# A change to a kernel

A Trainium2 kernel in raw Bass. Each change is traced through the code before it is run; then its result is given, and at the end why.

## The inputs

From the reference program:

~~~python
kernel_name = 'mk_adj_preln_d2_adj_r2_b048bf'
_drawn_inputs = setup_inputs
def setup_inputs(seed: int=0):
    np.random.seed(seed)
    _w = jnp.asarray
    def _rec_inputs():
        import jax
        import jax.numpy as jnp
        _gk = jax.random.key(seed)
        x = -0.0002928 + 1 * jax.random.normal(jax.random.fold_in(_gk, 1), (2048, 256), jnp.float32)
        _a = jax.random.bernoulli(jax.random.fold_in(_gk, 2), 0.000976562, (2048, 2048))
        _a = jnp.logical_or(_a, jnp.swapaxes(_a, -1, -2))
        _a = jnp.logical_or(_a, jnp.eye(2048, dtype=bool))
        _af = _a.astype(jnp.float32)
        _af = _af * jax.random.uniform(jax.random.fold_in(_gk, 3), (2048, 2048), jnp.float32, 0.05, 0.00012207)
        adj = _af
        return (x, adj)
    x, adj = _rec_inputs()
    def _L0_gnn_setup():
        import jax, jax.numpy as jnp
        import numpy as np
        N = 4096
        INPUT_DIM = 256
        HIDDEN_DIM = 128
        def gcn_layer(adj, x, w):
            return jax.nn.relu(adj @ (x @ w))
        key = jax.random.key(seed)
        ks = jax.random.split(key, 8)
        scale = 0.05
        X = jax.random.normal(ks[0], (N, INPUT_DIM), dtype=jnp.float32)
        adj_ = jax.random.uniform(ks[1], (N, N), dtype=jnp.float32) / N
        dims = [(INPUT_DIM, HIDDEN_DIM), (HIDDEN_DIM, HIDDEN_DIM), (HIDDEN_DIM, HIDDEN_DIM // 2), (HIDDEN_DIM // 2, HIDDEN_DIM), (HIDDEN_DIM, HIDDEN_DIM), (HIDDEN_DIM, INPUT_DIM)]
        Ws = [jax.random.normal(ks[2 + i], d, dtype=jnp.float32) * scale for i, d in enumerate(dims)]
        return {'X': X, 'adj_': adj_, 'W1': Ws[0], 'W2': Ws[1], 'W3': Ws[2], 'W4': Ws[3], 'W5': Ws[4], 'W6': Ws[5]}
    _L0_gnn_all = _L0_gnn_setup()
    _L0_gnn_in = {k: v for k, v in _L0_gnn_all.items() if k in ('W1', 'W2', 'W3', 'W4', 'W5', 'W6')}
    del _L0_gnn_all
    def _L1_gnn_setup():
        import jax, jax.numpy as jnp
        import numpy as np
        N = 4096
        IN_F = 256
        OUT_F = 256
        key = jax.random.key(seed)
        k1, k2, k3 = jax.random.split(key, 3)
        x = jax.random.normal(k1, (N, IN_F), dtype=jnp.float32)
        adj = jax.random.uniform(k2, (N, N), dtype=jnp.float32)
        W = jax.random.normal(k3, (IN_F, OUT_F), dtype=jnp.float32) * 0.1
        return {'x': x, 'adj': adj, 'W': W}
    _L1_gnn_all = _L1_gnn_setup()
    _L1_gnn_in = {k: v for k, v in _L1_gnn_all.items() if k in ('W',)}
    del _L1_gnn_all
    return {'x': x, 'adj': adj, 'L0_gnn_W1': _L0_gnn_in['W1'], 'L0_gnn_W2': _L0_gnn_in['W2'], 'L0_gnn_W3': _L0_gnn_in['W3'], 'L0_gnn_W4': _L0_gnn_in['W4'], 'L0_gnn_W5': _L0_gnn_in['W5'], 'L0_gnn_W6': _L0_gnn_in['W6'], 'L1_gnn_W': _L1_gnn_in['W']}
def setup_inputs(seed=0):
    import zlib
    import numpy as np
    out = dict(_drawn_inputs(seed))
    spreads = {}
    factors = {'L0_gnn_W1': 8.0,
     'L0_gnn_W2': 8.0,
     'L0_gnn_W3': 8.0,
     'L0_gnn_W4': 8.0,
     'L0_gnn_W5': 8.0,
     'L0_gnn_W6': 8.0}
    for name, (base, spread) in spreads.items():
        noise = np.random.default_rng([zlib.crc32(name.encode()), seed]).standard_normal(out[name].shape)
        drawn = base * np.exp(spread * noise) if base else spread * noise
        out[name] = jnp.asarray(drawn.astype(out[name].dtype))
    for name, factor in factors.items():
        out[name] = (out[name] * factor).astype(out[name].dtype)
    return out
~~~

## The kernel

This version passes the check below. Parts that the changes do not touch are left out, as marked.

~~~python
from contextlib import ExitStack
import concourse.bass as bass
from concourse import mybir
P = 128
F32 = mybir.dt.float32
F16 = mybir.dt.float16
BF16 = mybir.dt.bfloat16
I32 = mybir.dt.int32
ALU = mybir.AluOpType
ACT = mybir.ActivationFunctionType
AX = mybir.AxisListType
RMAX = bass.bass_isa.ReduceOp.max
EXPONENT = 0x7F800000
MIRROR = 0x7F000000
TINY = 1e-30
R_SLACK = 1.02
TO_HALF = 2.0 ** -14
EPS = 1e-5
W3_ROOM = 2.0 ** 10
T4_ROOM = 2.0 ** -6
W4_ROOM = 2.0 ** 5
W5_ROOM = 2.0 ** 13
ONE_BIT = 2.0 ** 23 + 1.0
def adjacency_net(nc, x, adj, adj_t, w1, w2, w3, w4, w5, w6, w7, out):
    N, D = x.shape
    NC = N // P
    H = w1.shape[1]
    Q = w3.shape[1]
    IT = 512
    G = N // IT
    CG = IT // P
    LN_BOUND = float(D) ** 0.5
# ... lines 33 to 35 left out
    with ExitStack() as ctx:
        def sb(name, shape, dt):
            return ctx.enter_context(nc.sbuf_tensor(name, shape, dt))
        def sem(name):
            return ctx.enter_context(nc.semaphore(name))
        at_hi = sb("at_hi", [P, NC, N], F16)
        at_lo = sb("at_lo", [P, NC, N], F16)
        ring = sb("ring", [P, CG, N], F32)
        xs = sb("xs", [P, NC, D], F32)
        z_hi = sb("z_hi", [P, 2, NC, P], F16)
        z_lo = sb("z_lo", [P, 2, NC, P], F16)
        wts = sb("wts", [P, 5 * P + Q], F32)
        w6s = sb("w6s", [P, D], F32)
        w7s = sb("w7s", [P, 2, D], F32)
        zT = sb("zT", [P, IT], F32)
        eye = sb("eye", [P, P], F32)
        eyeb = sb("eyeb", [P, P], BF16)
        onesb = sb("onesb", [P, P], BF16)
        tabrow = sb("tabrow", [P, N], BF16)
        eye2 = sb("eye2", [P, Q], F16)
        ones = sb("ones", [P, P], F32)
        stat = sb("stat", [P, CG, 6], F32)
        mv = sb("mv", [P, NC, 2], F32)
        var = sb("var", [P, NC], F32)
        half = sb("half", [P, NC], F32)
        rstd = sb("rstd", [P, NC], F32)
        nbias = sb("nbias", [P, NC], F32)
        rowsum = sb("rowsum", [P, NC], F32)
        colk = sb("colk", [P, NC], F32)
# ... lines 65 to 68 left out
        degree = sb("degree", [P, NC], F32)
        ainv = sb("ainv", [P, NC], F32)
        ascale = sb("ascale", [P, NC], F32)
        cnorm = sb("cnorm", [P, 8], F32)
        R = sb("R", [P, 1], F32)
        K = sb("K", [P, 8], F32)
# ... lines 75 to 104 left out
        spare = sb("spare", [P, CG], F32)
        W1 = wts[:, 0:2 * P].rearrange("p (h n) -> p h n", h=2)
        W2 = wts[:, 2 * P:3 * P]
        W3 = wts[:, 3 * P:3 * P + Q]
        W5 = wts[:, 3 * P + Q:4 * P + Q]
        W4 = wts[:, 4 * P + Q:5 * P + Q]
        def flat(t, i, dt):
            return t[:, i, :, :].rearrange("p c f -> p (c f)").bitcast(dt)
        h_c = [flat(t, 1, F32).rearrange("p (c f) -> p c f", c=CG) for t in (z_hi, z_lo)]
        z1_h = [flat(t, 0, F32).rearrange("p (c f) -> p c f", c=NC // 2) for t in (z_hi, z_lo)]
        abs_h = [flat(t, 1, BF16) for t in (z_hi, z_lo)]
        hT = at_hi[:, :, N - IT:N].bitcast(F32)
        diag = w7s[:, :, :].bitcast(BF16)
        absw = at_lo[:, NC - 1, 0:3 * P + Q].bitcast(BF16)
        slot3 = ring[:, 3, :].bitcast(F16)
        again = (ring[:, 0, :], ring[:, 2, :])
        w7_halves = slot3[:, 0:4 * D].rearrange("p (s h n) -> p s h n", s=2, h=2)
        w6_halves = slot3[:, 4 * D:6 * D].rearrange("p (s n) -> p s n", s=2)
        x6 = ring[:, 0, 0:CG * D].rearrange("p (c f) -> p c f", c=CG)
        pT = ring[:, 1, 0:IT]
        gsrc = (pT, zT[:, :])
        gT = slot3[:, 6 * D:6 * D + 4 * IT].rearrange("p (h s n) -> p h s n", h=2, s=2)
        tH = gT[:, 0]
        mH = gT[:, 1]
        w45_halves = slot3[:, 6 * D + 4 * IT:6 * D + 4 * IT + 4 * P].rearrange("p (w s n) -> p w s n", w=2, s=2)
# ... lines 130 to 134 left out
        def abs_of(c):
            if c in (NC - 4, NC - 3):
                return abs_h[c % 2]
            return at_lo[:, c + CG if c < NC - CG else 2 * NC - 3 - c, :].bitcast(BF16)
        def z1_of(c):
            return z1_h[c // (NC // 2)][:, c % (NC // 2), :]
        acc = ctx.enter_context(nc.psum_tensor("acc", [P, G * IT], F32))
        work = ctx.enter_context(nc.psum_tensor("work", [P, G, IT], F32))
        work01 = work[:, 0:2, :].rearrange("p b n -> p (b n)")
        work2 = work01.rearrange("p (c f) -> p c f", c=CG)
        last4 = [acc[:, 2 * IT:2 * IT + D], acc[:, 3 * IT:3 * IT + D], work[:, 2, 0:D], work[:, 3, 0:D]]
        pieces = ((0, 1), (1, 2), (2, 4), (4, 8), (8, 12), (12, 16))
        x_in = [sem(f"x_in{p}") for p in range(len(pieces) - 1)]
# ... lines 148 to 152 left out
        consts = sem("consts")
        eyes = sem("eyes")
        absw_done = sem("absw_done")
        norm_mm = sem("norm_mm")
# ... lines 157 to 159 left out
        ln_var = sem("ln_var")
        ln_pow = sem("ln_pow")
        ln_ready = sem("ln_ready")
        xm_done = sem("xm_done")
        hT_mm = sem("hT_mm")
        hT_done = sem("hT_done")
        z1_mm = sem("z1_mm")
        z1_ready = sem("z1_ready")
        l1_mm = sem("l1_mm")
        r_mm = sem("r_mm")
        red_done = sem("red_done")
        redm_done = sem("redm_done")
        diag_ready = sem("diag_ready")
        tab_mm = sem("tab_mm")
        tab_ready = sem("tab_ready")
        z_mm = sem("z_mm")
        z_act = sem("z_act")
        z_split = sem("z_split")
        abs_done = sem("abs_done")
        a_scale = sem("a_scale")
        a_hi = sem("a_hi")
        a_lo = sem("a_lo")
        acc_done = sem("acc_done")
        t_ready = sem("t_ready")
        z_scale = sem("z_scale")
        zmax_done = sem("zmax_done")
        gmax_done = sem("gmax_done")
# ... lines 187 to 210 left out
        W_LOADS = 5
        TAB_BANK = (0, 1, 0, 1)
        block = ctx.enter_context(nc.Block())
        @block.sync
        def _(sp):
            def load_x(p):
                a, b = (0, pieces[1][1]) if p == 0 else pieces[p + 1]
                sp.dma_start(xs[:, a:b, :], x_v[:, a:b, :]).then_inc(x_in[p], 16)
            def load_columns(c):
                sp.dma_start(ring[:, c % CG, :], adj_t[c * P:(c + 1) * P, :]).then_inc(row_in[c % CG], 16)
            load_x(0)
            sp.dma_start(W1, w1.rearrange("(h p) n -> p h n", p=P)).then_inc(w_first, 16)
            sp.dma_start(ring[:, 0, 0:N // 2], adj_t[0:P, 0:N // 2]).then_inc(left_in, 16)
            sp.dma_start(ring[:, 0, N // 2:N], adj_t[0:P, N // 2:N]).then_inc(row_in[0], 16)
            load_x(1)
            load_columns(1)
            load_x(2)
            load_columns(2)
            for dst, src in ((W2, w2), (W3, w3), (W5, w5), (W4[0:Q, :], w4), (W4[Q:P, :], w4)):
                sp.dma_start(dst, src).then_inc(w_in, 16)
            load_columns(3)
            load_x(3)
            load_x(4)
            sp.dma_start(w6s[:, :], w6).then_inc(w_late, 16)
            for c in range(CG, NC):
                sp.wait_ge(l1_mm, c - CG + 1)
                sp.wait_ge(a_lo, c - CG + 1)
                load_columns(c)
            sp.wait_ge(tab_mm, G)
            sp.dma_start(w7s[:, :, :], w7.rearrange("(h p) n -> p h n", p=P)).then_inc(w_late, 16)
            sp.wait_ge(acc_done, G)
            sp.wait_ge(a_lo, NC)
            for b in range(NC):
                if b >= 2:
                    sp.wait_ge(deg_row, b - 1)
                sp.dma_start(again[b % 2], adj[b * P:(b + 1) * P, :]).then_inc(again_in[b % 2], 16)
            stores = [CG * g for g in range(G)] + [NC - 2, NC - 1, NC]
            for c, d in zip(stores, stores[1:]):
                sp.wait_ge(o_done, d)
                sp.dma_start(out_v[:, c:d, :], xs[:, c:d, :]).then_inc(stored, 16)
            sp.wait_ge(stored, 16 * (len(stores) - 1))
        @block.gpsimd
        def _(pool):
            nc.gpsimd.memset(half[:, :], -0.5).then_inc(consts, 1)
            nc.gpsimd.memset(ones[:, :], 1.0).then_inc(consts, 1)
            nc.gpsimd.memset(eye[:, :], 0.0).then_inc(pool_step, 1)
            pool.wait_ge(pool_step, 1)
            nc.gpsimd.affine_select(out=eye[:, :], in_=eye[:, :], compare_op=ALU.not_equal, fill=1.0, base=0,
                                    pattern=[[-1, P]], channel_multiplier=1).then_inc(consts, 1)
            nc.gpsimd.memset(mirror[:, :], MIRROR).then_inc(consts, 1)
            pool.wait_ge(consts, 4)
            pool_steps = [1]
            def pool_then(ins):
                pool_steps[0] += 1
                ins.then_inc(pool_step, 1)
                pool.wait_ge(pool_step, pool_steps[0])
            def deviations(p):
                a, b = pieces[p]
                pool.wait_ge(ln_var, p + 1)
                nc.gpsimd.tensor_tensor(rstd[:, a:b], var[:, a:b], half[:, a:b], ALU.pow).then_inc(ln_pow, 1)
            def column_scale(c):
                c = slice(c, c + 1)
                pool.wait_ge(abs_done, c.stop)
                nc.gpsimd.tensor_scalar(colz[:, c], rowsum[:, c], TINY, TO_HALF, ALU.max, ALU.mult)
                pool_then(nc.gpsimd.tensor_scalar(colk[:, c], rowsum[:, c], TINY, TO_HALF * ONE_BIT, ALU.max, ALU.mult))
                pool_then(nc.gpsimd.tensor_tensor(colz[:, c], colk[:, c], colz[:, c], ALU.subtract))
                pool_then(nc.gpsimd.tensor_tensor(ainv[:, c], colk[:, c], colz[:, c], ALU.subtract))
                nc.gpsimd.tensor_tensor(ascale[:, c].bitcast(I32), mirror[:, :], ainv[:, c].bitcast(I32),
                                        ALU.subtract).then_inc(a_scale, 1)
            deviations(0)
            deviations(1)
# ... lines 282 to 307 left out
        def _(act):
            def hT_copy(p):
                a, b = pieces[p]
                act.wait_ge(hT_mm, p + 1)
                nc.scalar.activation(hT[:, a:b, :], work01[:, 0:(b - a) * D].rearrange("p (c f) -> p c f", c=b - a),
                                     ACT.Copy).then_inc(hT_done, 1)
            def column_sums(c):
                if c == 0:
                    act.wait_ge(left_in, 16)
                act.wait_ge(row_in[c % CG], 16 * (c // CG) + 16)
                if c >= NC - 2:
                    act.wait_ge(r_mm, 3)
                nc.scalar.activation(abs_of(c), ring[:, c % CG, :], ACT.Abs,
                                     accum_out=rowsum[:, c:c + 1]).then_inc(abs_done, 1)
            def high_halves(c):
                act.wait_ge(a_scale, c + 1)
                act.wait_ge(z1_mm, [k for k, (a, b) in enumerate(pieces) if a <= c < b][0] + 1)
                nc.scalar.activation(at_hi[:, c, :], ring[:, c % CG, :], ACT.Copy,
                                     scale=ascale[:, c:c + 1]).then_inc(a_hi, 1)
            def tab_copy(g):
                act.wait_ge(tab_mm, g + 1)
                nc.scalar.activation(tabrow[:, g * IT:(g + 1) * IT], work[:, TAB_BANK[g], :],
                                     ACT.Copy).then_inc(tab_ready, 1)
            hT_copy(0)
            hT_copy(1)
            column_sums(0)
            for c in range(NC - 1):
                column_sums(c + 1)
                if c == 0:
                    hT_copy(2)
                if c == 1:
                    hT_copy(3)
                high_halves(c)
                if c == 1:
                    act.wait_ge(w_in, 16 * W_LOADS)
                    nc.scalar.activation(absw, wts[:, 2 * P:5 * P + Q], ACT.Abs).then_inc(absw_done, 1)
                if c == 8:
                    tab_copy(0)
                    tab_copy(1)
                if c == NC - 3:
                    tab_copy(2)
            high_halves(NC - 1)
            tab_copy(3)
            def z_bank(l, it, width):
                b = work[:, 0, :] if l == 5 else acc[:, bass.ds(it * IT, CG * width)]
                return b.rearrange("p (c f) -> p c f", c=CG)
            def hi(l, it, width, relu=False):
                act.wait_ge(z_mm, it + (4 * l - 3))
                if relu:
                    act.wait_ge(z_split, it + 4 * (l - 1))
                    nc.scalar.activation(tmp[:, :, 0:Q], z_bank(l, it, Q), ACT.Relu).then_inc(z_act, 1)
                else:
                    nc.scalar.activation(z_hi[:, l % 2, bass.ds(it * CG, CG), 0:width],
                                         z_bank(l, it, width), ACT.Copy,
                                         scale=mm[:, l + 1:l + 2]).then_inc(z_act, 1)
            def row_degrees(b):
                act.wait_ge(again_in[b % 2], 16 * (b // 2) + 16)
                nc.scalar.activation(again[b % 2], again[b % 2], ACT.Copy,
                                     accum_out=degree[:, b:b + 1]).then_inc(deg_row, 1)
            def t_hi(l, it):
# ... lines 368 to 374 left out
                src, scale = {2: (zT[:, :], tmul2[:, 0:1]), 3: (zT[:, :], mm[:, 4:5]), 4: (pT, tmul4[:, 0:1])}[l]
                nc.scalar.activation(tH[:, 0, :], src, ACT.Copy, scale=scale).then_inc(t_high, 1)
            def mid_hi(it):
                act.wait_ge(mid_mm, it + 1)
                if it > 0:
                    act.wait_ge(z_mm, it + 4 * 3)
                nc.scalar.activation(mH[:, 0, :], work[:, it, :], ACT.Relu).then_inc(mid_high, 1)
            act.wait_ge(z_scale, 1)
            for it in range(G):
# ... lines 384 to 391 left out
            for it in range(G):
                t_hi(3, it)
                hi(3, it, P, relu=True)
                row_degrees(CG * 2 + it)
            act.wait_ge(z_scale, 4)
# ... lines 397 to 407 left out
            def g6_high(it):
                act.wait_ge(acc_done, 4 * 5 + it + 1)
                nc.scalar.activation(gT[:, 0, 0, :], acc[:, it * IT:(it + 1) * IT], ACT.Copy,
                                     scale=gmul[:, 0:1]).then_inc(g_hi, 1)
            def normed(dst, k, r, n):
                return nc.scalar.activation(dst, xs[:, k:k + 1, :], ACT.Relu, scale=r[:, k:k + 1], bias=n[:, k:k + 1])
# ... lines 414 to 423 left out
            def identity(it):
                if it > 0:
                    act.wait_ge(yt_mm, it)
                for c in range(CG):
                    last = normed(y32[:, c:c + 1, :], it * CG + c, rstd_i, nbias_i)
                last.then_inc(yI_done, 1)
            def identity_copy(it):
                act.wait_ge(yt_mm, it + 1)
                for h in range(2):
                    last = nc.scalar.activation(yI[:, h, :], work[:, h, :], ACT.Copy)
                last.then_inc(yI_copied, 1)
            def g_high(it, h):
                act.wait_ge(t_ready, 4 * 5 + 2 * it + h + 1)
                nc.scalar.activation(gT[:, h, 0, :], gsrc[h], ACT.Copy).then_inc(g_hi, 1)
            def result_relu(it):
                if it > 0:
                    act.wait_ge(o_done, it * CG)
                for c in range(CG):
                    act.wait_ge(gw_mm, it * CG + (c + 1))
                    nc.scalar.activation(tmp[:, c, :], last4[c], ACT.Relu,
                                         scale=dO[:, bass.ds(it * CG + c, 1)]).then_inc(o_relu, 1)
# ... lines 445 to 457 left out
        def _(dve):
            steps = [0]
            def step(ins):
                steps[0] += 1
                ins.then_inc(dve_step, 1)
                dve.wait_ge(dve_step, steps[0])
            def loop_step(ins, i, per, n):
                if per == 0:
                    step(ins)
                    return
                ins.then_inc(dve_step, 1)
                dve.wait_ge(dve_step, i * per + (steps[0] + n))
            def scale_of(l, bound, signal, count):
                step(nc.vector.tensor_scalar(bnd[:, l:l + 1], bound, TINY, TO_HALF, ALU.max, ALU.mult))
                step(nc.vector.tensor_scalar(zinv[:, l:l + 1].bitcast(I32), bnd[:, l:l + 1].bitcast(I32), EXPONENT,
                                             None, ALU.bitwise_and))
                nc.vector.reciprocal(zmul[:, l:l + 1], zinv[:, l:l + 1]).then_inc(signal, 1)
                dve.wait_ge(signal, count)
            dve.wait_ge(consts, 3)
            nc.vector.tensor_copy(eyeb[:, :], eye[:, :]).then_inc(eyes, 1)
            nc.vector.tensor_copy(onesb[:, :], ones[:, :]).then_inc(eyes, 1)
            nc.vector.tensor_tensor(eye2[:, :], eye[:, 0:Q], eye[:, Q:P], ALU.add).then_inc(eyes, 1)
            def ln_stats(p):
                a, b = pieces[p]
                dve.wait_ge(x_in[max(p - 1, 0)], 16)
                for c in range(a, b):
                    last = nc.vector.bn_stats(stat[:, c - a, :], xs[:, c, :])
                step(last)
                for c in range(a, b):
                    last = nc.vector.bn_aggr(mv[:, c, :], stat[:, c - a, :])
                step(last)
                nc.vector.tensor_scalar(var[:, a:b], mv[:, a:b, 1], EPS, None, ALU.add).then_inc(ln_var, 1)
            def centred(p):
                a, b = pieces[p]
                if p >= 4:
                    dve.wait_ge(hT_mm, p - 1)
                for c in range(a, b):
                    last = nc.vector.tensor_scalar(h_c[c // CG % 2][:, c % CG, :], xs[:, c, :], mv[:, c, 0:1], 0.0,
                                                   ALU.subtract, ALU.max)
                last.then_inc(xm_done, 1)
            def z1_scaled(p):
                a, b = pieces[p]
                dve.wait_ge(ln_pow, p + 1)
                dve.wait_ge(z1_mm, p + 1)
                for c in range(a, b):
                    last = nc.vector.tensor_scalar(z1_of(c), work[:, 3, (c - a) * P:(c - a + 1) * P], rstd[:, c:c + 1],
                                                   None, ALU.mult)
                last.then_inc(z1_ready, 1)
            def column_scale(c):
                c = slice(c, c + 1)
                dve.wait_ge(abs_done, c.stop)
                dve.wait_ge(a_scale, c.start)
                step(nc.vector.tensor_scalar(colz[:, c], rowsum[:, c], TINY, TO_HALF, ALU.max, ALU.mult))
                step(nc.vector.tensor_scalar(ainv[:, c].bitcast(I32), colz[:, c].bitcast(I32), EXPONENT, None,
                                             ALU.bitwise_and))
                nc.vector.reciprocal(ascale[:, c], ainv[:, c]).then_inc(a_scale, 1)
            def hT_taken(p):
                a, b = pieces[p]
                dve.wait_ge(hT_mm, p + 1)
                nc.vector.tensor_copy(hT[:, a:b, :], work01[:, 0:(b - a) * D].rearrange(
                    "p (c f) -> p c f", c=b - a)).then_inc(hT_done, 1)
            def low_halves(c):
                dve.wait_ge(a_hi, c + 1)
                if c >= CG:
                    dve.wait_ge(r_mm, c // CG if c < NC - 2 else 5)
                nc.vector.scalar_tensor_tensor(out=at_lo[:, c, :], in0=ring[:, c % CG, :], scalar=ascale[:, c:c + 1],
                                               in1=at_hi[:, c, :], op0=ALU.mult, op1=ALU.subtract).then_inc(a_lo, 1)
            def diagonals(g):
                dve.wait_ge(a_scale, (g + 1) * CG)
                if g >= 2:
                    dve.wait_ge(tab_mm, g - 1)
                nc.vector.tensor_tensor(diag[:, g % 2, :].rearrange("p (c n) -> p c n", c=CG),
                                        eyeb[:, :].unsqueeze(1).to_broadcast([P, CG, P]),
                                        ainv[:, g * CG:(g + 1) * CG].unsqueeze(2).to_broadcast([P, CG, P]),
                                        ALU.mult).then_inc(diag_ready, 1)
            def w1_maximum():
                dve.wait_ge(w_first, 16)
                nc.vector.tensor_reduce(red[:, 2:3], W1, AX.XY, ALU.max, apply_absolute_value=True)
            def z_maximum(l, width):
                step(nc.vector.tensor_reduce(colz[:, :], z_hi[:, (l - 1) % 2, :, 0:width], AX.X, ALU.max,
                                             apply_absolute_value=True))
                step(nc.vector.tensor_tensor(colz[:, :], colz[:, :], ascale[:, :], ALU.mult))
                nc.vector.tensor_reduce(zmax[:, l:l + 1], colz[:, :], AX.X, ALU.max).then_inc(zmax_done, 1)
            def evacuate(l, it, relu):
                if l == 1 and it > 0:
                    dve.wait_ge(z_mm, it)
                dve.wait_ge(acc_done, it + (4 * (l - 1) + 1))
                src, t, d = acc[:, bass.ds(it * IT, IT)], tabrow[:, bass.ds(it * IT, IT)], pT if l == 4 else zT[:, :]
                if relu:
                    ins = nc.vector.scalar_tensor_tensor(out=d, in0=src, scalar=0.0, in1=t, op0=ALU.max, op1=ALU.mult)
                else:
                    ins = nc.vector.tensor_tensor(d, src, t, ALU.mult)
                ins.then_inc(t_ready, 1)
            def lo(l, it, width):
                dve.wait_ge(z_act, it + (4 * l - 3))
                c = bass.ds(it * CG, CG)
                if width == P:
                    dst = z_lo[:, l % 2, c, :]
                else:
                    dst = z_hi[:, l % 2, c, Q:P]
                src = work[:, 0, :] if l == 5 else acc[:, bass.ds(it * IT, CG * width)]
                nc.vector.scalar_tensor_tensor(
                    out=dst, in0=src.rearrange("p (c f) -> p c f", c=CG),
                    scalar=mm[:, l + 1:l + 2], in1=z_hi[:, l % 2, c, 0:width], op0=ALU.mult,
                    op1=ALU.subtract).then_inc(z_split, 1)
            def scale_of_t4():
                step(nc.vector.tensor_scalar(tinv4[:, :], gmax[:, 4:5], K[:, 7:8], TINY * TO_HALF, ALU.mult, ALU.max))
                step(nc.vector.tensor_scalar(tinv4[:, :].bitcast(I32), tinv4[:, :].bitcast(I32), EXPONENT, None,
                                             ALU.bitwise_and))
                step(nc.vector.reciprocal(tmul4[:, :], tinv4[:, :]))
                step(nc.vector.tensor_scalar(tmul4[:, :], tmul4[:, :], T4_ROOM, None, ALU.mult))
                step(nc.vector.tensor_tensor(wboth[:, :], wboth[:, :], tinv4[:, :], ALU.mult))
            def scale_of_t2():
                step(nc.vector.tensor_scalar(tinv2[:, :], gmax[:, 2:3], K[:, 7:8], TINY * TO_HALF, ALU.mult, ALU.max))
                step(nc.vector.tensor_scalar(tinv2[:, :].bitcast(I32), tinv2[:, :].bitcast(I32), EXPONENT, None,
                                             ALU.bitwise_and))
                nc.vector.tensor_tensor(w3back[:, :], w3back[:, :], tinv2[:, :], ALU.mult)
                step(nc.vector.reciprocal(tmul2[:, :], tinv2[:, :]))
# ... lines 576 to 603 left out
            def own_maxima():
                nc.vector.tensor_reduce(red[:, 1:2], ainv[:, :], AX.X, ALU.max)
                dve.wait_ge(r_mm, 5)
                nc.vector.tensor_reduce(red[:, 0:1], work[:, 2, :], AX.X, ALU.max).then_inc(red_done, 1)
            def bounds():
                dve.wait_ge(redm_done, 1)
                step(nc.vector.tensor_scalar(R[:, :], redm[:, 0:1], R_SLACK, None, ALU.mult))
                step(nc.vector.tensor_scalar(K[:, 7:8], R[:, :], redm[:, 1:2], TO_HALF, ALU.mult, ALU.mult))
                step(nc.vector.tensor_scalar(K[:, 2:3], K[:, 7:8], cnorm[:, 2:3], redm[:, 2:3], ALU.mult, ALU.mult))
                step(nc.vector.tensor_scalar(bnd[:, 2:3], K[:, 2:3], float(D), TINY * TO_HALF, ALU.mult, ALU.max))
                take_scale(2)
            def more_bounds():
                nc.vector.tensor_scalar(K[:, 3:4], K[:, 7:8], cnorm[:, 3:4], None, ALU.mult)
                nc.vector.tensor_scalar(K[:, 4:5], K[:, 7:8], 1.0, None, ALU.mult)
                nc.vector.tensor_scalar(K[:, 6:7], K[:, 7:8], 1.0, None, ALU.mult)
                step(nc.vector.tensor_scalar(K[:, 5:6], K[:, 7:8], cnorm[:, 5:6], cnorm[:, 4:5], ALU.mult, ALU.mult))
            def weight_norms():
                dve.wait_ge(norm_mm, 1)
                for l, n, width in ((2, 0, P), (3, P, Q), (5, P + Q, P), (4, 2 * P + Q, P)):
                    last = nc.vector.tensor_reduce(cnorm[:, l:l + 1], work[:, 2, n:n + width], AX.X, ALU.max)
                last.then_inc(norm_read, 1)
            for p in range(2):
                ln_stats(p)
                centred(p)
            z1_scaled(0)
            ln_stats(2)
            centred(2)
            z1_scaled(1)
            ln_stats(3)
            centred(3)
            w1_maximum()
            z1_scaled(2)
            for c in range(NC - 2):
                if c == 5:
                    diagonals(0)
                    hT_taken(4)
                if c == 7:
                    diagonals(1)
                if c == 9:
                    hT_taken(5)
                if c == 11:
                    diagonals(2)
                if c == 2:
                    weight_norms()
                if c % 4 == 2 and c < 12:
                    z1_scaled(c // 4 + 3)
                low_halves(c)
                if c in (3, 7):
                    ln_stats(c // 4 + 4)
                    centred(c // 4 + 4)
                if c == NC - 4:
                    column_scale(NC - 2)
            dve.wait_ge(tab_ready, 1)
            evacuate(1, 0, True)
            column_scale(NC - 1)
            diagonals(3)
            own_maxima()
            dve.wait_ge(tab_ready, 2)
            evacuate(1, 1, True)
            bounds()
            low_halves(NC - 2)
            dve.wait_ge(tab_ready, 3)
            evacuate(1, 2, True)
            lo(1, 0, P)
            lo(1, 1, P)
            dve.wait_ge(tab_ready, 4)
            evacuate(1, 3, True)
            lo(1, 2, P)
            low_halves(NC - 1)
            lo(1, 3, P)
            more_bounds()
            dve.wait_ge(z_split, 4)
            def split(l, it):
                if l == 3:
                    dve.wait_ge(z_act, it + (4 * l - 3))
                    c = bass.ds(it * CG, CG)
                    step(nc.vector.tensor_copy(z_hi[:, 1, c, 0:Q], tmp[:, :, 0:Q]))
                    nc.vector.tensor_tensor(z_hi[:, 1, c, Q:P], tmp[:, :, 0:Q], z_hi[:, 1, c, 0:Q],
                                            ALU.subtract).then_inc(z_split, 1)
                else:
                    lo(l, it, Q if l == 2 else P)
            def t_lo(l, it):
                dve.wait_ge(t_high, 4 * (l - 2) + it + 1)
                src, scale = {2: (zT[:, :], tmul2[:, 0:1]), 3: (zT[:, :], mm[:, 4:5]), 4: (pT, tmul4[:, 0:1])}[l]
                nc.vector.scalar_tensor_tensor(out=tH[:, 1, :], in0=src, scalar=scale, in1=tH[:, 0, :], op0=ALU.mult,
                                               op1=ALU.subtract).then_inc(t_split, 1)
            def mid_lo(it):
                dve.wait_ge(mid_high, it + 1)
                nc.vector.scalar_tensor_tensor(out=mH[:, 1, :], in0=work[:, it, :], scalar=0.0, in1=mH[:, 0, :],
                                               op0=ALU.max, op1=ALU.subtract).then_inc(mid_split, 1)
            def halved(w, k, room, halves, signal):
                step(nc.vector.tensor_scalar(w, w, wrec[:, k:k + 1], room, ALU.mult, ALU.mult))
                step(nc.vector.tensor_copy(halves[:, 0], w))
                nc.vector.tensor_tensor(halves[:, 1], w, halves[:, 0], ALU.subtract).then_inc(signal, 1)
            def weight_powers():
                step(nc.vector.tensor_scalar(wpow[:, :], cnorm[:, 3:6], TINY, None, ALU.max))
                step(nc.vector.tensor_scalar(wpow[:, :].bitcast(I32), wpow[:, :].bitcast(I32), EXPONENT, None,
                                             ALU.bitwise_and))
                nc.vector.tensor_scalar(w3back[:, :], wpow[:, 0:1], 1.0 / W3_ROOM, None, ALU.mult)
                nc.vector.tensor_scalar(wboth[:, :], wpow[:, 1:2], wpow[:, 2:3], 1.0 / (T4_ROOM * W4_ROOM * W5_ROOM),
                                        ALU.mult, ALU.mult)
                step(nc.vector.reciprocal(wrec[:, :], wpow[:, :]))
            def late_maxima():
                dve.wait_ge(w_late, 32)
                nc.vector.tensor_reduce(wmax[:, 0:1], w6s[:, :], AX.X, ALU.max, apply_absolute_value=True)
                nc.vector.tensor_reduce(wmax[:, 1:2], w7s[:, :, :], AX.XY, ALU.max,
                                        apply_absolute_value=True).then_inc(wmax_done, 1)
            def degrees():
                dve.wait_ge(deg_row, NC)
                nc.vector.tensor_scalar(t16[:, :], degree[:, :], 1.0, None, ALU.add).then_inc(deg_sum, 1)
            def degree_scale():
                dve.wait_ge(deg_pow, 1)
                step(nc.vector.tensor_tensor(dY[:, :], dcol[:, :], ainv[:, :], ALU.mult))
                step(nc.vector.tensor_reduce(zmax[:, 6:7], dcol[:, :], AX.X, ALU.max))
                nc.vector.tensor_reduce(zmax[:, 7:8], dY[:, :], AX.X, ALU.max).then_inc(zmax_done, 1)
# ... lines 719 to 789 left out
            def g_low(h):
                nc.vector.tensor_tensor(gT[:, h, 1, :], gsrc[h], gT[:, h, 0, :], ALU.subtract).then_inc(g_split, 1)
            def layer_6(it):
                dve.wait_ge(g_hi, it + 1)
                nc.vector.scalar_tensor_tensor(out=gT[:, 0, 1, :], in0=acc[:, it * IT:(it + 1) * IT],
                                               scalar=gmul[:, 0:1], in1=gT[:, 0, 0, :], op0=ALU.mult,
                                               op1=ALU.subtract).then_inc(g_split, 1)
# ... lines 797 to 838 left out
            def result(it):
                for c in range(CG):
                    dve.wait_ge(o_relu, it * CG + (c + 1))
                    k = bass.ds(it * CG + c, 1)
                    nc.vector.tensor_tensor(xs[:, k, :], xs[:, k, :], tmp[:, c:c + 1, :], ALU.add).then_inc(o_done, 1)
# ... lines 844 to 853 left out
            result(G - 1)
        @block.tensor
        def _(pe):
            def keep_warm(n, bank):
                for _ in range(n):
                    nc.tensor.matmul(work[:, bank, 0:P], ones[:, :], ones[:, :], start=True, stop=True)
            def transposes(p):
                a, b = pieces[p]
                pe.wait_ge(xm_done, p + 1)
                if p > 0:
                    pe.wait_ge(hT_done, p)
                if p == 5:
                    pe.wait_ge(tab_ready, 2)
                for c in range(a, b):
                    for h in range(2):
                        n = (2 * (c - a) + h) * P
                        last = nc.tensor.transpose(work01[:, n:n + P], h_c[c // CG % 2][:, c % CG, h * P:(h + 1) * P],
                                                   eye[:, :])
                last.then_inc(hT_mm, 1)
            def first_z(p):
                a, b = pieces[p]
                pe.wait_ge(hT_done, p + 1)
                if p == 0:
                    pe.wait_ge(w_first, 16)
                else:
                    pe.wait_ge(z1_ready, p)
                for c in range(a, b):
                    for h in range(2):
                        last = nc.tensor.matmul(work[:, 3, (c - a) * P:(c - a + 1) * P],
                                                hT[:, c, h * P:(h + 1) * P], W1[:, h, :], start=h == 0, stop=h == 1)
                last.then_inc(z1_mm, 1)
            def first_product(c, it):
                return nc.tensor.matmul(acc[:, it * IT:(it + 1) * IT], z1_of(c),
                                        ring[:, c % CG, it * IT:(it + 1) * IT], start=c == 0, stop=c == NC - 1)
# ... lines 888 to 896 left out
                    if c == 0 and it == G // 2:
                        pe.wait_ge(row_in[0], 16)
                    last = first_product(c, it)
                last.then_inc(l1_mm, 1)
            def row_sums(cs):
                for c in cs:
                    pe.wait_ge(abs_done, c + 1)
                    for t in range(G):
                        last = nc.tensor.matmul(work[32 * t:32 * t + 32, 2, :], onesb[:, 0:32],
                                                abs_of(c)[:, t * IT:(t + 1) * IT], start=c == 0, stop=c == NC - 1)
                last.then_inc(r_mm, 1)
            def tab_rows(g):
                pe.wait_ge(diag_ready, g + 1)
                pe.wait_ge(hT_done, 5 if g < 2 else 6)
                if g == 3:
                    pe.wait_ge(tab_ready, 2)
                nc.tensor.matmul(work[:, TAB_BANK[g], :], onesb[:, :], diag[:, g % 2, :], start=True,
                                 stop=True).then_inc(tab_mm, 1)
            def weight_norm_products():
                pe.wait_ge(absw_done, 1)
                nc.tensor.matmul(work[:, 2, 0:2 * P + Q], onesb[:, :], absw[:, 0:2 * P + Q], start=True, stop=True)
                nc.tensor.matmul(work[:, 2, 2 * P + Q:3 * P + Q], onesb[0:Q, :], absw[0:Q, 2 * P + Q:3 * P + Q],
                                 start=True, stop=True).then_inc(norm_mm, 1)
            def products(l, out_, j, i, first=False, last=False, n=IT):
                if l == 7:
                    zh, zl = z_hi[:, 0, j, :], z_lo[:, 0, j, :]
                elif l == 8:
                    zh, zl = y1[:, 0, j, :], y1[:, 1, j, :]
                else:
                    zh, zl = z_hi[:, (l - 1) % 2, j, :], z_lo[:, (l - 1) % 2, j, :]
# ... lines 927 to 955 left out
            def bank(it):
                return acc[:, bass.ds(it * IT, IT)]
            def to_nodes(l, it, w, width):
                pe.wait_ge(t_ready, it + (4 * (l - 1) + 1))
                for c in range(CG):
                    last = nc.tensor.matmul(acc[:, bass.ds(it * IT + c * width, width)], zT[:, c * P:(c + 1) * P], w,
                                            start=True, stop=True)
                last.then_inc(z_mm, 1)
            def halves_product(out_, h, c, w, start=True, stop=True):
                hi, lo = gT[:, h, 0, c * P:(c + 1) * P], gT[:, h, 1, c * P:(c + 1) * P]
                nc.tensor.matmul(out_, lo, w[:, 0], start=start, stop=False)
                nc.tensor.matmul(out_, hi, w[:, 1], start=False, stop=False)
                return nc.tensor.matmul(out_, hi, w[:, 0], start=False, stop=stop)
            def small_a(l, it):
                if l == 1:
                    to_nodes(1, it, W2, H)
                elif l == 2:
                    pe.wait_ge(w3_split, 1)
                    pe.wait_ge(t_split, it + 1)
                    for c in range(CG):
                        out_ = acc[:, bass.ds(it * IT + c * Q, Q)]
                        t_high_, t_low_ = tH[:, 0, c * P:(c + 1) * P], tH[:, 1, c * P:(c + 1) * P]
                        nc.tensor.matmul(out_, t_low_, w3_halves[:, 0], start=True, stop=False)
                        nc.tensor.matmul(out_, t_high_, w3_halves[:, 1], start=False, stop=False)
                        last = nc.tensor.matmul(out_, t_high_, w3_halves[:, 0], start=False, stop=True)
                    last.then_inc(z_mm, 1)
                elif l == 3:
                    pe.wait_ge(t_split, it + 5)
                    for c in range(CG):
                        out_ = acc[:, it * IT + c * Q:it * IT + (c + 1) * Q]
                        nc.tensor.matmul(out_, tH[:, 1, c * P:(c + 1) * P], eye2[:, :], start=True, stop=False)
                        last = nc.tensor.matmul(out_, tH[:, 0, c * P:(c + 1) * P], eye2[:, :], start=False, stop=True)
                    last.then_inc(z_mm, 1)
                elif l == 4:
                    pe.wait_ge(t_split, it + 9)
                    pe.wait_ge(w45_split, 2)
                    w4 = w45_halves[:, 0]
                    nc.tensor.matmul(work[:, it, :], w4[:, 0], tH[:, 1, :], start=True, stop=False)
                    nc.tensor.matmul(work[:, it, :], w4[:, 1], tH[:, 0, :], start=False, stop=False)
                    nc.tensor.matmul(work[:, it, :], w4[:, 0], tH[:, 0, :], start=False, stop=True).then_inc(mid_mm, 1)
                elif l == 5:
                    pe.wait_ge(t_ready, it + (4 * 4 + 1))
                    pe.wait_ge(z_split, it + 4 * 4)
                    for c in range(CG):
                        last = nc.tensor.transpose(work[:, 0, c * P:(c + 1) * P], zT[:, c * P:(c + 1) * P], eye[:, :])
                    last.then_inc(z_mm, 1)
                elif l == 6:
                    pe.wait_ge(g_split, it + 1)
                    for c in range(CG):
                        last = halves_product(work2[:, c, :], 0, c, w6_halves)
                    last.then_inc(z_mm, 1)
            def small_b(it):
                pe.wait_ge(mid_split, it + 1)
                w5 = w45_halves[:, 1]
                for c in range(CG):
                    out_, n = acc[:, it * IT + c * P:it * IT + (c + 1) * P], slice(c * P, (c + 1) * P)
                    nc.tensor.matmul(out_, mH[:, 1, n], w5[:, 0], start=True, stop=False)
                    nc.tensor.matmul(out_, mH[:, 0, n], w5[:, 1], start=False, stop=False)
                    last = nc.tensor.matmul(out_, mH[:, 0, n], w5[:, 0], start=False, stop=True)
                last.then_inc(z_mm, 1)
            pe.wait_ge(consts, 3)
# ... lines 1017 to 1041 left out
            columns(8)
            tab_rows(0)
            tab_rows(1)
            columns(9)
            transposes(5)
# ... lines 1047 to 1049 left out
            row_sums(range(8, 12))
            tab_rows(2)
            def last_columns(its, cs):
                for c in cs:
                    pe.wait_ge(row_in[c % CG], 16 * (c // CG) + 16)
                for it in its:
                    for c in cs:
                        done = first_product(c, it)
                    if cs[-1] == NC - 1:
                        done.then_inc(acc_done, 1)
            pe.wait_ge(z1_ready, 6)
            last_columns((0, 1), (12, 13))
            row_sums((12, 13))
            last_columns((0, 1), (14,))
            last_columns((0, 1), (15,))
            last_columns((2,), (12, 13))
            row_sums((14, 15))
            small_a(1, 0)
            last_columns((2,), (14, 15))
            tab_rows(3)
            last_columns((3,), (12, 13))
            small_a(1, 1)
            last_columns((3,), (14, 15))
            small_a(1, 2)
            def slots(l, it, of):
                return {{2: 5 if l == 2 else 2, 6: 5 if l == 6 else 2}.get(of, 2): lambda: small_a(l, it)}
            unit(2, bank(0), 0, slots(1, G - 1, 2), z_count=1)
            with pe.Fori(1, G) as it:
                unit(2, bank(it), it * IT, slots(2, it - 1, 2))
            early, late = range(12), range(12, NC)
            pe.wait_ge(z_split, 6)
            narrow_unit(3, 1, js=range(2))
# ... lines 1082 to 1101 left out
            def y_transposed(it):
# ... lines 1103 to 1105 left out
                for h in range(2):
                    for c in range(CG):
                        last = nc.tensor.transpose(work[:, h, c * P:(c + 1) * P], y32[:, c, h * P:(h + 1) * P],
                                                   eye[:, :])
                last.then_inc(yt_mm, 1)
            def last_product(it, h):
                pe.wait_ge(g_split, it * 2 + (4 + 1 + h))
                for c in range(CG):
                    done = halves_product(last4[c], h, c, w7_halves[:, :, h], start=h == 0, stop=h == 1)
                    if h == 1:
                        done.then_inc(gw_mm, 1)
            def very_last_product():
                for c in range(CG):
                    if c % 2 == 0:
                        pe.wait_ge(t_ready, 4 * 5 + 2 * G + c // 2)
                    nc.tensor.matmul(last4[c], zT[:, c * P:(c + 1) * P], w7s[:, 1, :], start=False,
                                     stop=True).then_inc(gw_mm, 1)
            def last_small():
                pe.wait_ge(x_relu, G - 1)
                small_a(6, G - 1)
            def next_first_product(it):
                pe.wait_ge(o_relu, it * CG)
                last_product(it, 0)
# ... lines 1129 to 1144 left out
_INS = ["x", "adj", "adj_t", "L0_gnn_W1", "L0_gnn_W2", "L0_gnn_W3", "L0_gnn_W4", "L0_gnn_W5", "L0_gnn_W6", "L1_gnn_W"]
def kernel(**inputs):
# ... lines 1147 to 1152 left out
    for name in _INS:
        a = _np.ascontiguousarray(inputs["adj"].T if name == "adj_t" else inputs[name])
        arrays[f"in_{name}"] = a
        args.append(nc.dram_tensor(f"in_{name}", a.shape, _mybir.dt.from_np(a.dtype), kind="ExternalInput").ap())
    out = nc.dram_tensor("out", arrays["in_x"].shape, _mybir.dt.float32, kind="ExternalOutput").ap()
# ... lines 1158 to 1160 left out
~~~

## The check

Each version is built for the chip and then run in the instruction-level simulator with its race detector on. The run must end, and the outputs must be finite and agree with the reference within bounds. A version can fail by a data race, a semaphore race, a deadlock, NaN or inf, wrong values, a read of memory that it has not written, or a refusal by the build. The simulator fills memory that was never written with NaN and refuses most reads of bytes that still belong to an earlier tile.

## Change 1, to the kernel above

~~~diff
--- before.py
+++ after.py
@@ -49,7 +49,7 @@
         w7s = sb("w7s", [P, 2, D], F32)
         zT = sb("zT", [P, IT], F32)
         eye = sb("eye", [P, P], F32)
-        eyeb = sb("eyeb", [P, P], BF16)
+        tab_rows_dram = nc.dram_tensor("tab_rows", (NC, P), BF16, kind="Internal").ap()
         onesb = sb("onesb", [P, P], BF16)
         tabrow = sb("tabrow", [P, N], BF16)
         eye2 = sb("eye2", [P, Q], F16)
@@ -114,7 +114,7 @@
         z1_h = [flat(t, 0, F32).rearrange("p (c f) -> p c f", c=NC // 2) for t in (z_hi, z_lo)]
         abs_h = [flat(t, 1, BF16) for t in (z_hi, z_lo)]
         hT = at_hi[:, :, N - IT:N].bitcast(F32)
-        diag = w7s[:, :, :].bitcast(BF16)
+        tab_turned = w7s[0:CG, :, :].bitcast(BF16)
         absw = at_lo[:, NC - 1, 0:3 * P + Q].bitcast(BF16)
         slot3 = ring[:, 3, :].bitcast(F16)
         again = (ring[:, 0, :], ring[:, 2, :])
@@ -169,9 +169,10 @@
         r_mm = sem("r_mm")
         red_done = sem("red_done")
         redm_done = sem("redm_done")
-        diag_ready = sem("diag_ready")
         tab_mm = sem("tab_mm")
-        tab_ready = sem("tab_ready")
+        tab_cast = sem("tab_cast")
+        tab_out = sem("tab_out")
+        tab_in = [sem(f"tab_in{g}") for g in range(G)]
         z_mm = sem("z_mm")
         z_act = sem("z_act")
         z_split = sem("z_split")
@@ -232,11 +233,28 @@
             load_x(3)
             load_x(4)
             sp.dma_start(w6s[:, :], w6).then_inc(w_late, 16)
+            def tab_rows_out(g):
+                sp.wait_ge(tab_cast, g + 1)
+                sp.dma_start(tab_rows_dram[g * CG:(g + 1) * CG, :],
+                             tab_turned[:, g // 2, g % 2 * P:g % 2 * P + P]).then_inc(tab_out, 16)
+            def tab_rows_in(g):
+                sp.wait_ge(tab_out, 16 * (g + 1))
+                sp.dma_start(tabrow[:, g * IT:(g + 1) * IT],
+                             tab_rows_dram[g * CG:(g + 1) * CG, :].rearrange("c p -> (c p)").unsqueeze(0).to_broadcast(
+                                 [P, IT])).then_inc(tab_in[g], 16)
             for c in range(CG, NC):
                 sp.wait_ge(l1_mm, c - CG + 1)
                 sp.wait_ge(a_lo, c - CG + 1)
                 load_columns(c)
-            sp.wait_ge(tab_mm, G)
+                if c == 12:
+                    tab_rows_out(0)
+                    tab_rows_out(1)
+                if c == 13:
+                    tab_rows_in(0)
+                    tab_rows_in(1)
+            for g in range(2, G):
+                tab_rows_out(g)
+                tab_rows_in(g)
             sp.dma_start(w7s[:, :, :], w7.rearrange("(h p) n -> p h n", p=P)).then_inc(w_late, 16)
             sp.wait_ge(acc_done, G)
             sp.wait_ge(a_lo, NC)
@@ -326,8 +344,8 @@
                                      scale=ascale[:, c:c + 1]).then_inc(a_hi, 1)
             def tab_copy(g):
                 act.wait_ge(tab_mm, g + 1)
-                nc.scalar.activation(tabrow[:, g * IT:(g + 1) * IT], work[:, TAB_BANK[g], :],
-                                     ACT.Copy).then_inc(tab_ready, 1)
+                nc.scalar.activation(tab_turned[:, g // 2, g % 2 * P:g % 2 * P + P], work[0:CG, TAB_BANK[g], 0:P],
+                                     ACT.Copy).then_inc(tab_cast, 1)
             hT_copy(0)
             hT_copy(1)
             column_sums(0)
@@ -347,7 +365,6 @@
                 if c == NC - 3:
                     tab_copy(2)
             high_halves(NC - 1)
-            tab_copy(3)
             def z_bank(l, it, width):
                 b = work[:, 0, :] if l == 5 else acc[:, bass.ds(it * IT, CG * width)]
                 return b.rearrange("p (c f) -> p c f", c=CG)
@@ -474,7 +491,6 @@
                 nc.vector.reciprocal(zmul[:, l:l + 1], zinv[:, l:l + 1]).then_inc(signal, 1)
                 dve.wait_ge(signal, count)
             dve.wait_ge(consts, 3)
-            nc.vector.tensor_copy(eyeb[:, :], eye[:, :]).then_inc(eyes, 1)
             nc.vector.tensor_copy(onesb[:, :], ones[:, :]).then_inc(eyes, 1)
             nc.vector.tensor_tensor(eye2[:, :], eye[:, 0:Q], eye[:, Q:P], ALU.add).then_inc(eyes, 1)
             def ln_stats(p):
@@ -522,14 +538,9 @@
                     dve.wait_ge(r_mm, c // CG if c < NC - 2 else 5)
                 nc.vector.scalar_tensor_tensor(out=at_lo[:, c, :], in0=ring[:, c % CG, :], scalar=ascale[:, c:c + 1],
                                                in1=at_hi[:, c, :], op0=ALU.mult, op1=ALU.subtract).then_inc(a_lo, 1)
-            def diagonals(g):
-                dve.wait_ge(a_scale, (g + 1) * CG)
-                if g >= 2:
-                    dve.wait_ge(tab_mm, g - 1)
-                nc.vector.tensor_tensor(diag[:, g % 2, :].rearrange("p (c n) -> p c n", c=CG),
-                                        eyeb[:, :].unsqueeze(1).to_broadcast([P, CG, P]),
-                                        ainv[:, g * CG:(g + 1) * CG].unsqueeze(2).to_broadcast([P, CG, P]),
-                                        ALU.mult).then_inc(diag_ready, 1)
+            def last_tab_copy():
+                dve.wait_ge(tab_mm, G)
+                nc.vector.tensor_copy(tab_turned[:, 1, P:2 * P], work[0:CG, TAB_BANK[3], 0:P]).then_inc(tab_cast, 1)
             def w1_maximum():
                 dve.wait_ge(w_first, 16)
                 nc.vector.tensor_reduce(red[:, 2:3], W1, AX.XY, ALU.max, apply_absolute_value=True)
@@ -635,14 +646,9 @@
             z1_scaled(2)
             for c in range(NC - 2):
                 if c == 5:
-                    diagonals(0)
                     hT_taken(4)
-                if c == 7:
-                    diagonals(1)
                 if c == 9:
                     hT_taken(5)
-                if c == 11:
-                    diagonals(2)
                 if c == 2:
                     weight_norms()
                 if c % 4 == 2 and c < 12:
@@ -653,20 +659,20 @@
                     centred(c // 4 + 4)
                 if c == NC - 4:
                     column_scale(NC - 2)
-            dve.wait_ge(tab_ready, 1)
+            dve.wait_ge(tab_in[0], 16)
             evacuate(1, 0, True)
             column_scale(NC - 1)
-            diagonals(3)
             own_maxima()
-            dve.wait_ge(tab_ready, 2)
+            last_tab_copy()
+            dve.wait_ge(tab_in[1], 16)
             evacuate(1, 1, True)
             bounds()
             low_halves(NC - 2)
-            dve.wait_ge(tab_ready, 3)
+            dve.wait_ge(tab_in[2], 16)
             evacuate(1, 2, True)
             lo(1, 0, P)
             lo(1, 1, P)
-            dve.wait_ge(tab_ready, 4)
+            dve.wait_ge(tab_in[3], 16)
             evacuate(1, 3, True)
             lo(1, 2, P)
             low_halves(NC - 1)
@@ -863,7 +869,7 @@
                 if p > 0:
                     pe.wait_ge(hT_done, p)
                 if p == 5:
-                    pe.wait_ge(tab_ready, 2)
+                    pe.wait_ge(tab_cast, 2)
                 for c in range(a, b):
                     for h in range(2):
                         n = (2 * (c - a) + h) * P
@@ -906,12 +912,12 @@
                                                 abs_of(c)[:, t * IT:(t + 1) * IT], start=c == 0, stop=c == NC - 1)
                 last.then_inc(r_mm, 1)
             def tab_rows(g):
-                pe.wait_ge(diag_ready, g + 1)
+                pe.wait_ge(a_scale, (g + 1) * CG)
                 pe.wait_ge(hT_done, 5 if g < 2 else 6)
-                if g == 3:
-                    pe.wait_ge(tab_ready, 2)
-                nc.tensor.matmul(work[:, TAB_BANK[g], :], onesb[:, :], diag[:, g % 2, :], start=True,
-                                 stop=True).then_inc(tab_mm, 1)
+                if g >= 2:
+                    pe.wait_ge(tab_cast, g - 1)
+                nc.tensor.transpose(work[0:CG, TAB_BANK[g], 0:P], ainv[:, g * CG:(g + 1) * CG],
+                                    eye[:, :]).then_inc(tab_mm, 1)
             def weight_norm_products():
                 pe.wait_ge(absw_done, 1)
                 nc.tensor.matmul(work[:, 2, 0:2 * P + Q], onesb[:, :], absw[:, 0:2 * P + Q], start=True, stop=True)
@@ -1065,8 +1071,8 @@
             last_columns((2,), (12, 13))
             row_sums((14, 15))
             small_a(1, 0)
+            tab_rows(3)
             last_columns((2,), (14, 15))
-            tab_rows(3)
             last_columns((3,), (12, 13))
             small_a(1, 1)
             last_columns((3,), (14, 15))
~~~

### Trace

1. The diff, hunk by hunk.
- `eyeb` (SBUF) goes; DRAM `tab_rows_dram` [16, 128] BF16 comes.
- `diag` becomes `tab_turned`, a BF16 view [4, 2, 512] of `w7s` on partitions 0 to 3.
- `diag_ready` and `tab_ready` go; `tab_cast`, `tab_out` and four `tab_in[g]` come.
- SP: `tab_rows_out(g)` and `tab_rows_in(g)`, for g=0,1 inside the column loop and g=2,3 after it; the wait on `tab_mm` goes.
- ACT: `tab_copy` writes `tab_turned` from `work[0:4, bank, 0:128]`; `tab_copy(3)` goes.
- DVE: the `eyeb` copy and its `eyes` increment go; `diagonals` goes; `last_tab_copy` comes; four waits become `tab_in[g]`.
- PE: `transposes(5)` waits on `tab_cast`; `tab_rows` becomes a transpose of `ainv`; `tab_rows(3)` moves ahead of `last_columns((2,), (14, 15))`.

2. Values and shapes. For group g the transpose puts `ainv[p, 4g+c]` at `work[c, bank, p]`. DRAM row 4g+c then holds 128 values, and `"c p -> (c p)"` gives 512 contiguous values repeated over 128 partitions. So `tabrow[:, 512g+128c+p]` is `ainv[p, 4g+c]`, which is what ones times the diagonal gave. `ainv` is masked with EXPONENT on DVE, and on Pool it is the rounding-constant difference, so it is meant as a power of two and BF16 holds it. Slots for g=0..3 are (0, 0:128), (0, 128:256), (1, 0:128), (1, 128:256), all distinct; `last_tab_copy` uses the fourth. The views match in shape.

3. Operand legality. The transpose reads fp32 `ainv` [128, 4] and fp32 `eye`, and writes 4 PSUM partitions by 128 fp32 columns in one bank. ACT and DVE read PSUM and write SBUF as BF16, so the rule on narrow PSUM writes does not apply. The DMAs touch only SBUF and DRAM with equal dtypes; the repeated element is in the source, not the destination.

4. Are the bytes of `ainv` ready for PE? `pe.wait_ge(a_scale, (g + 1) * CG)` asks for 4, 8, 12, 16. Pool waits for its `ainv` write before the increment; DVE orders `ainv` before its reciprocal with `step`. The last two columns are DVE's, with `dve.wait_ge(a_scale, c.start)` keeping the counts in order. Closed by the 16 for g=3.

5. PSUM banks. g=0 and 1 use banks 0 and 1 after `hT_done` 5. `transposes(5)` waits `tab_cast` 2 before reusing both. g=2 (bank 0) and g=3 (bank 1) wait `hT_done` 6, so the last hT read is over. `own_maxima` reads bank 2, away from bank 1. `last_tab_copy` waits `tab_mm` 4, and `evacuate(1, 1)` follows it on DVE, which `small_a(1, 1)` waits for.

6. Can `tab_cast` reach 3 through DVE's increment while ACT's third is absent? ACT issues `tab_copy(2)` in trip c=13 and `column_sums(15)` in trip 14. DVE's `column_scale(15)` waits `abs_done` 16 before `last_tab_copy`. ACT is strict FIFO, so ACT's third increment comes first. The mixed counter is ordered.

7. Deadlock around the last group. DVE: `evacuate(1, 0)` after `tab_in[0]`, `column_scale(15)`, `own_maxima` (needs `r_mm` 5), then `tab_mm` 4. PE: `row_sums((14, 15))` makes `r_mm` 5, `small_a(1, 0)` needs `t_ready` 1 already given, and `tab_rows(3)` needs `a_scale` 16. ACT needs only `tab_mm` 3 before column 15. SP at c=12 needs `tab_cast` 2, which follows PE's `columns(8)` and does not depend on load 13. No cycle appears. SP then takes g=2 at `tab_cast` 3 and g=3 at 4, with no wait on the w7 load.

8. Reuse of `w7s`. The w7 load is issued after `tab_rows_in(3)` waited `tab_out` 64, the total of four outputs. All reads of `tab_turned` have therefore ended, and the casts precede through `tab_cast`.

9. Removed increments. `eyes` formerly reached 3 and now reaches 2. No wait on it is printed (lines 1017 to 1041 are left out), so whether one asks for 3 cannot be settled. If one asked for 2, it now includes both the `onesb` and `eye2` writes. No verdict rests there. No printed line still names `eyeb`, `diag`, `diag_ready` or `tab_ready`.

10. The DRAM round trip, with semaphore values. At c=12 SP issues
`tab_rows_out(0)`: wait `tab_cast` 1, DMA, `.then_inc(tab_out, 16)`;
`tab_rows_out(1)`: wait `tab_cast` 2, DMA, `.then_inc(tab_out, 16)`.
Between them there is no wait on `tab_out`. At c=13 SP waits `l1_mm` 10 and `a_lo` 10, issues load 13, then `sp.wait_ge(tab_out, 16)` for `tab_rows_in(0)`. Does 16 mean that output 0 has landed?

11. Testing that question. `l1_mm` comes from PE's products and `a_lo` from DVE's `low_halves`; neither follows completion of either output. `tab_cast` 2 follows ACT's second copy, not output 0. So both DMAs may be in flight together, each adding 16 to one counter. The Trainium skill's DMA page says completion is not FIFO per issuing engine, and warns that with two DMAs in flight on one semaphore a partial-count wait can be filled by the later DMA. Here each output has a slowest dimension of 4, so k=4 by that page's rule: each adds 12 at once and 4 as data lands. Two outputs give 24 before any byte has landed, already above 16. The wait for `tab_rows_in(0)` can be met by increments of both, and rows 0 to 3 of `tab_rows_dram` could be read early.

12. Do the other waits share this? `tab_rows_in(1)` waits 32, the whole sum, and is sound. g=2 starts after 32 was seen and waits 48 with one output in flight; g=3 starts after 48 and waits 64. The four `tab_in[g]` each have one DMA. Only the threshold 16 is ambiguous. The intervening column wait gives time in practice, but no ordering edge.

13. Weighing. Values, shapes, banks, the mixed `tab_cast` and the progress of all queues hold. The fault met first is the wait for 16 on `tab_out` while two outputs with unordered increments are outstanding; the DRAM read it guards is the consequence. With the race detector on, the forecast is a semaphore race at `tab_rows_in(0)`. The residual doubt is that by c=13 both outputs will usually have landed, so a detector that follows only actual timing would stay silent; an unseen `eyes` wait is a smaller one.

Verdict before the run: it fails with a semaphore race (chance of passing: 20 in 100).

### Result

The version failed with a semaphore race.

~~~text
SemaphoreRace: SP (I-104) waits for semaphore $134 tab_out >= 16, which can be met by SP (I-97) (incremented it to 16) and also by SP (I-99) (incremented it to 32): on hardware the wait may pass after either.
~~~

## Trying a fix

Step 11 found this fault. I-104 is the wait of `tab_rows_in(0)` for `tab_out >= 16`; I-97 and I-99 are the DMAs of `tab_rows_out(0)` and `tab_rows_out(1)`. The repair tried here makes that wait ask for their joint total, 32, leaving the later thresholds 32, 48 and 64 as they are.

~~~diff
--- before.py
+++ after.py
@@ -239,5 +239,5 @@
                              tab_turned[:, g // 2, g % 2 * P:g % 2 * P + P]).then_inc(tab_out, 16)
             def tab_rows_in(g):
-                sp.wait_ge(tab_out, 16 * (g + 1))
+                sp.wait_ge(tab_out, 16 * max(g + 1, 2))
                 sp.dma_start(tabrow[:, g * IT:(g + 1) * IT],
                              tab_rows_dram[g * CG:(g + 1) * CG, :].rearrange("c p -> (c p)").unsqueeze(0).to_broadcast(
~~~

At 32 both outputs are counted in full, so neither increment can stand in for the other. Outputs 2 and 3 are issued after the waits for 32 and 48, so 48 and 64 stay unambiguous. The extra wait adds no cycle, since output 1 is already issued at c=12. What remains is a later fault that the first one hid: the `eyes` count in left-out lines, or `tab_cast` counting both ACT and DVE, which the wait on `abs_done` 16 orders. Chance of passing: 83 in 100.

The patched version passed the check.

The pass confirms that a threshold of 32 ends the semaphore race and that neither fear in the forecast, the `eyes` count or `tab_cast`, fails this check; it was not run on a chip. The patch cures the fault: `tab_rows_in(0)` now waits for both outputs. It gives up only the chance to start that read before output 1 lands. The DRAM round trip stays, and no other printed wait needs the mend.

## Why change 1 failed

The deciding rule is in the Trainium skill's DMA page: completion is not FIFO per issuing engine, and a partial count of a semaphore shared by DMAs in flight does not prove that the earlier one landed. Before the change no DMA stood here: ACT wrote `tabrow` itself, and DVE waited for `tab_ready`.

By that page a chip could be harmed too: the broadcast could read rows of `tab_rows_dram` before they land and put wrong scales in `tabrow` (not run).

The trace in hindsight. The forecast was right. Steps 10 and 11 decided it, and step 12 correctly isolates the one ambiguous threshold.

Step 7 is false in "ACT needs only `tab_mm` 3 before column 15". `column_sums(15)` also waits for `r_mm` 3 and `row_in[3]` 64, and load 15 waits for `l1_mm` 12 and `a_lo` 12. The absence of a deadlock still stands, as the patched version passed.

Step 4's Pool counts and step 9 rest partly on left-out lines. The pass settles step 9 in the simulator, since the patched version leaves `eyes` at 2. The message settles step 13's doubt for this run: the detector did not stay silent, but reported a second possible source for the wait.

To carry over. When a change sends several DMAs through one new semaphore, list at each wait those that may be in flight together. A threshold below their full sum does not prove that one particular DMA has landed, even when one queue issued them in order. A DMA that the wait does not count is harmless only if its increments are ordered after the wait, or after the increments that the wait counts, as with outputs 2 and 3 here.
